# A change to a kernel

A Trainium2 kernel in raw Bass. Each change is traced through the code before it is run; then its result is given, and at the end why.

## The inputs

From the reference program:

~~~python
kernel_name = 'mk_flamingo_gated_d1_seqx_r8_4f330a'
~~~

The reference program's inputs, by name, type and shape:

~~~text
x: float32 [4, 256, 256]
ctx_1024: float32 [4, 64, 128]
mask_BxS2_bf1: bool [4, 64]
g_xattn: float32 [1]
g_ffn: float32 [1]
L0_xattn_Wq: float32 [256, 2048]
L0_xattn_Wk: float32 [128, 1024]
L0_xattn_Wv: float32 [128, 1024]
L0_xattn_Wo: float32 [2048, 256]
L0_ffn_gate_w: float32 [4, 256]
L0_ffn_w1: float32 [4, 512, 256]
L0_ffn_w3: float32 [4, 512, 256]
L0_ffn_w2: float32 [4, 256, 512]
L0_ffn_sw1: float32 [256, 256]
L0_ffn_sw3: float32 [256, 256]
L0_ffn_sw2: float32 [256, 256]
~~~

## The kernel

This version passes the check below. Parts that the changes do not touch are left out, as marked.

~~~python
import math
from contextlib import ExitStack
import concourse.bass as bass
from concourse import mybir
F32 = mybir.dt.float32
F32R = mybir.dt.float32r
BF16 = mybir.dt.bfloat16
I32 = mybir.dt.int32
U32 = mybir.dt.uint32
U8 = mybir.dt.uint8
ALU = mybir.AluOpType
ACT = mybir.ActivationFunctionType
AX = mybir.AxisListType
P = 128
NB, T, D = 4, 256, 256
S, DV = 64, 128
NH, NG, HD = 16, 8, 128
KD = D // P
NT = NB * T // P
TPB = T // P
NE, H, HS = 4, 512, 256
JE, JS = H // P, HS // P
NM = JS + NE * JE
SW = NH * S
KVQ = 2 * HD + 2 * D
UPC = 2 * KD * P
FFC = UPC + D
REG = 2 * SW * KD
NBLK = 2 * NT + NE - 1
NJ = NT
NCOL = NE * NJ + NE - 1
RS = 4
SCALE = float(HD) ** -0.5
EPS = 1e-5
MASKED = 1e30
HALVES = [(0, 4), (4, 8)]
GROUPS = [(0, 4), (4, 8)]
FIRST = (2 * 4 * P - NE * (P - 1) + P - 1) // P
# ... lines 39 to 42 left out
def build(nc, x, ctxT_kv0, mask, gates, kvq, wo, gwT, ffn, ident_c, before_c, out):
    with ExitStack() as ctx:
        def sb(name, shape, dt=F32):
            return ctx.enter_context(nc.sbuf_tensor(name, shape, dt))
        def sem(name):
            return ctx.enter_context(nc.semaphore(name))
        reg = sb("reg", [P, 2 * NB * REG], F32R)
        reg_at = nc.sbuf_base - 2 * NB * REG * 4
        def over(name, at, shape, dt):
            return nc.alloc_sbuf_tensor_at(name, shape, dt, offset=reg_at + at * 4)
# ... lines 53 to 64 left out
        before = sb("before", [P, NE * NE])
# ... lines 66 to 140 left out
        WE = JE * FFC
# ... lines 142 to 160 left out
        VT = probs[:, 1, 0:2 * NB * S].rearrange("p (s n) -> p s n", s=2)
# ... lines 162 to 167 left out
        x2d = nc.dram_tensor("x2d", (NT * P, D), F32, kind="Internal").ap()
        bankP, bankQ, bankR, bankS = [ctx.enter_context(nc.psum_tensor(f"bank{c}", [P, 2, 512], F32)) for c in "PQRS"]
# ... lines 170 to 220 left out
        def by_head(ap):
            return ap.rearrange("p (h s) -> p h s", s=S)
# ... lines 223 to 284 left out
        def _(pe):
# ... lines 286 to 341 left out
            def scores(n):
# ... lines 343 to 345 left out
                scores_half(n, 1).then_inc(sc_ps, 1)
            def turn_p(n, q):
                if q == 0:
                    pe.wait_ge(p_ok, n + 1)
                for g in range(NG // 2):
                    c = (q * NG // 2 + g) * P
                    mm = pe.transpose(bankR[:, q, g * P:(g + 1) * P], probs[:, n % 2, c:c + P], ident[:, :])
                mm.then_inc(pt_ps, 1)
            def attend(n, q):
                if q == 0:
                    wait(pe, x1_ok, n if n < NT - 3 else NT - 3 if n == NT - 1 else 0)
                    if n == NT - 3:
                        pe.wait_ge(sub_ok, NT - 1)
                pe.wait_ge(pt_lo, n * 2 + q + 1)
                for g in range(q * NG // 2, (q + 1) * NG // 2):
                    mm = split3(pe, pv_acc[n], PT_hi[:, g, :], PT_lo[:, g, :], VO_hi[:, n // TPB, g, :], VO_lo[:, n // TPB, g, :],
                                g == 0, g == NG - 1)
                if q == 1:
                    mm.then_inc(pv_ps, 1)
            def attend_and_turn(n):
                for q in range(2):
                    attend(n, q)
                    if n + 1 < NT:
                        turn_p(n + 1, q)
                    if q == 0 and n >= 2:
                        gate_logits(n - 2)
            def turn_x2(n):
                pe.wait_ge(xn2_ok, n + 1)
                wait(pe, lg_rd, n)
                for k in range(KD):
                    mm = pe.transpose(turn_ps[:, k * P:(k + 1) * P], xn2[:, n % 2, k * P:(k + 1) * P], ident[:, :])
                mm.then_inc(x2_ps, 1)
            def gate_logits(n):
                pe.wait_ge(x2_lo, n + 1)
                for k in range(KD):
                    for i, half in enumerate((xT_hi, xT_lo)):
                        mm = pe.matmul(turn_ps[:, 0:2 * NE], half[:, k, cols(n)], gw[:, k, :], start=k + i == 0, stop=k + i == KD)
                mm.then_inc(lg_ps, 1)
            def shared_up(n):
                pe.wait_ge(x2_lo, n + 1)
                wait(pe, s_gate, n - 1)
                mats = "p s (m k n) -> p k m s n"
                for k in range(KD):
                    mm = split3(pe, su_ps[n % 2], xT_hi[:, k, cols(n)], xT_lo[:, k, cols(n)],
                                w_hi[:, :, 0:UPC].rearrange(mats, m=2, k=KD)[:, k], w_lo[:, :, 0:UPC].rearrange(mats, m=2, k=KD)[:, k],
                                k == 0, k == KD - 1)
                mm.then_inc(s_up, 1)
            def shared_turn(n):
                pe.wait_ge(s_gate, n + 1)
                wait(pe, s_lo, n)
                for j in range(JS):
                    mm = pe.transpose(sh_ps[:, j * P:(j + 1) * P], s_hid[:, n % 2, j * P:(j + 1) * P], ident[:, :])
                mm.then_inc(s_ps, 1)
            def shared_down(n):
                pe.wait_ge(s_lo, n + 1)
                wait(pe, s_out, n)
                for j in range(JS):
                    o = slice(j * P, (j + 1) * P)
                    mm = split3(pe, sd_ps, sT_hi[:, n % 2, o], sT_lo[:, n % 2, o], w_hi[:, j, UPC:FFC], w_lo[:, j, UPC:FFC],
                                j == 0, j == JS - 1)
                mm.then_inc(s_dn, 1)
            def places(h):
                t0, t1 = GROUPS[h]
                pe.wait_ge(keep_ok, h + 1)
                if h == 0:
                    pe.wait_ge(made_ok, 2)
                    pe.wait_ge(sub_ok, NT)
                else:
                    pe.wait_ge(tokt_ok, 1)
                pe.matmul(place_ps[h][:, t0:t1, :], earlier[:, :], keep16[:, t0:t1, :], start=True, stop=False, skip_group_check=True)
                for t in range(t1 - 1):
                    a = max(t + 1, t0)
                    pe.matmul(place_ps[h][:, a:t1, :], ones16[:, :], keep16[:, t, :].unsqueeze(1).to_broadcast([P, t1 - a, NE]),
                              start=False, stop=t == t1 - 2, skip_group_check=True)
                for t in range(t1):
                    mm = pe.matmul(count_ps[h], ones16[:, :], keep16[:, t, :], start=False, stop=t == t1 - 1, skip_group_check=True)
                mm.then_inc(place_done, 1)
# ... lines 423 to 433 left out
            def weight_table(h):
# ... lines 435 to 443 left out
                mm.then_inc(wgt_ps, 1)
            def turn_block(i):
                pe.wait_ge(gx_ld[i % 4], 16 * (i // 4 + 1))
                if i == 0:
                    pe.wait_ge(lg_rd, NT)
                wait(pe, g_lo, i)
                for k in range(KD):
                    mm = pe.transpose(turn_ps[:, k * P:(k + 1) * P], x_blk[:, i % 4, k * P:(k + 1) * P], ident[:, :])
                mm.then_inc(g_ps, 1)
            def expert_of(i):
                if i in (0, FIRST):
                    pe.wait_ge(list_ok, 1 if i == 0 else 2)
                return pe.value_load(exp_of[0:1, i:i + 1], min_val=0, max_val=NE - 1)
# ... lines 457 to 474 left out
                mm.then_inc(h_ps, 1)
            def down_block(i, e):
                pe.wait_ge(h_lo, i + 1)
                wait(pe, y_ok, i)
                hi = e_hi[:, bass.ds(e, 1), :].rearrange("p a (j c) -> p (a j) c", c=FFC)
                lo = e_lo[:, bass.ds(e, 1), :].rearrange("p a (j c) -> p (a j) c", c=FFC)
                for j in range(JE):
                    o = slice(j * P, (j + 1) * P)
                    mm = split3(pe, y_acc, hT_hi[:, i % 2, o], hT_lo[:, i % 2, o], hi[:, j, UPC:FFC], lo[:, j, UPC:FFC],
                                j == 0, j == JE - 1)
                mm.then_inc(y_ps, 1)
            keys_values(0, 0, 0)
            heads(0)
            with pe.Fori(1, NG // 2 - 1) as it:
                heads(it)
            pe.wait_ge(const_ld, 80)
            it = NG // 2 - 1
            keys_values(NG - 1, 1, it)
            query_side(NG - 2, 0)
            output_side(NG - 2, 0, it)
            query_side(NG - 1, 1)
            turn_x(0)
            output_side(NG - 1, 1, it)
            pe.wait_ge(onerow_ok, 1)
            pe.wait_ge(bias_ok, 1)
            pe.wait_ge(kv_sb, NG)
            pe.wait_ge(a_lo, 2 * NG)
            pe.wait_ge(xt_lo, 1)
            scores_half(0, 0).then_inc(sc_half, 1)
            scores_half(0, 1).then_inc(sc_ps, 1)
            turn_x(1)
            scores(1)
            scores(2)
            pe.wait_ge(vo_lo, 2 * NG)
            turn_p(0, 0)
            turn_p(0, 1)
            turn_x(2)
            scores(3)
            attend_and_turn(0)
            pe.wait_ge(xt_lo, 3)
            turn_x(3)
            scores(4)
            attend_and_turn(1)
            pe.wait_ge(xt_lo, 4)
            turn_x2(0)
            pe.wait_ge(gwlo_ok, 1)
            for n in range(2, 5):
                scores(n + 3)
                attend_and_turn(n)
                turn_x2(n - 1)
            attend_and_turn(5)
            turn_x2(4)
            attend_and_turn(6)
            turn_x2(5)
            attend(7, 0)
            gate_logits(5)
            places(0)
            pe.wait_ge(wf_lo, JS)
            pe.wait_ge(x1_ok, NT - 2)
            shared_up(0)
            attend(7, 1)
            turn_x2(6)
            pe.wait_ge(x1_ok, NT - 1)
            shared_up(1)
            shared_turn(0)
            gate_logits(6)
            shared_up(2)
            shared_turn(1)
            turn_x2(7)
            pe.wait_ge(settled, 1)
            shared_down(0)
            shared_up(3)
            gate_logits(7)
            shared_turn(2)
            shared_down(1)
            shared_up(4)
            shared_turn(3)
            shared_down(2)
            token_table(0)
            shared_up(5)
            shared_turn(4)
            shared_down(3)
            shared_up(6)
            shared_turn(5)
            shared_down(4)
            shared_up(7)
            shared_turn(6)
            shared_down(5)
            places(1)
            e = [expert_of(0)]
            shared_turn(7)
            turn_block(0)
            shared_down(6)
            pe.wait_ge(wf_lo, NM)
            for i in range(NBLK):
                if i + 1 < NBLK:
                    turn_block(i + 1)
                up_block(i, e[i])
                if i == 0:
                    shared_down(7)
                    pe.wait_ge(s_out, NT)
                if i + 1 < NBLK:
                    e.append(expert_of(i + 1))
                if 0 < i < NBLK - 1:
                    turn_hidden(i - 1)
                if 1 < i < NBLK - 1:
                    down_block(i - 2, e[i - 2])
                if i == 1:
                    weight_table(0)
                if i == 2:
                    token_table(1)
                if i == 5:
                    weight_table(1)
                if i == NBLK - 2:
                    down_block(NBLK - 3, e[NBLK - 3])
                    turn_hidden(NBLK - 2)
            down_block(NBLK - 2, e[NBLK - 2])
            turn_hidden(NBLK - 1)
            down_block(NBLK - 1, e[NBLK - 1])
        @block.scalar
        def _(act):
            def split_wq(g, s, n):
                act.wait_ge(kvq_ld[s], (n + 1) * 16)
                wait(act, a_ps, (g - 1) * 2)
                act.copy(w_hi[:, s, 0:2 * D], raw_kvq[:, s, 2 * HD:KVQ]).then_inc(wq_hi, 1)
            def split_k(g, s):
                act.wait_ge(kv_ps, g + 1)
                act.copy(KT_hi[:, s, :], bankP[:, s, 0:NB * S]).then_inc(k_hi, 1)
            def evict_query_side(g):
                for hh in range(2):
                    act.wait_ge(a_ps, g * 2 + hh + 1)
                    act.copy(A_hi[:, :, :, bass.ds(g * 2 * S + hh * S, S)],
                             bankQ[:, hh, :].rearrange("p (k b s) -> p k b s", k=KD, b=NB)).then_inc(a_hi, 1)
            def evict_output_side(g):
                for pair in range(2):
                    act.wait_ge(vo_ps, g * 2 + pair + 1)
                    act.copy(VO_hi[:, pair * 2:pair * 2 + 2, bass.ds(g, 1), :].rearrange("p b a n -> p b (a n)"),
                             bankR[:, pair, :].rearrange("p (b n) -> p b n", b=2)).then_inc(vo_hi, 1)
            def heads(it):
                g = it * 2
                split_wq(g + 1, 1, it)
                split_k(g + 1, 1)
                evict_query_side(g)
                evict_output_side(g)
                split_wq(g + 2, 0, it + 1)
                split_k(g + 2, 0)
                evict_query_side(g + 1)
                evict_output_side(g + 1)
            def normal_x(b):
                wait(act, xt_ps, b)
                for n in range(b * TPB, (b + 1) * TPB):
                    act.activation(xn0[:, n % TPB, :], xtile(n), ACT.Identity, bias=mrneg[:, n:n + 1],
                                   scale=rstd[:, n:n + 1]).then_inc(xn_ok, 1)
            def split_x(b):
                act.wait_ge(xt_ps, b + 1)
                act.copy(xT_hi[:, :, b * TPB * P:(b + 1) * TPB * P].rearrange("p k (t n) -> p t k n", n=P),
                         turn_ps.rearrange("p (t k n) -> p t k n", t=TPB, k=KD)).then_inc(xt_hi, 1)
            def exponent(n):
                act.wait_ge(sub_ok, n + 1)
                act.activation(probs[:, n % 2, :], probs[:, n % 2, :], ACT.Exp, scale=SCALE).then_inc(exp_ok, 1)
            def split_p(n, q):
                act.wait_ge(pt_ps, n * 2 + q + 1)
                act.copy(PT_hi[:, q * NG // 2:(q + 1) * NG // 2, :],
                         bankR[:, q, :].rearrange("p (g n) -> p g n", n=P)).then_inc(pt_hi, 1)
            def normal_x2(n):
                act.wait_ge(mrneg2_ok, n + 1)
                if n >= 2:
                    act.wait_ge(x2_ps, n - 1)
                    act.wait_ge(x2_st[n % 2], 16 * (n // 2))
                act.activation(xn2[:, n % 2, :], xtile(n), ACT.Identity, bias=mrneg2[:, n:n + 1], scale=rstd2[:, n:n + 1]).then_inc(xn2_ok, 1)
            def split_x2(n):
                act.wait_ge(x2_ps, n + 1)
                act.copy(xT_hi[:, :, cols(n)], turn_ps[:, 0:D].rearrange("p (k n) -> p k n", k=KD)).then_inc(x2_hi, 1)
            def split_w(m):
                s = (m + 2) % RS
                act.wait_ge(ffn_ld[s], (m // RS + 1) * 16)
                if m < JS:
                    act.wait_ge(a_ps, 2 * NG)
                    to = w_hi[:, m, :]
                else:
                    e, j = divmod(m - JS, JE)
                    act.wait_ge(*((sc_ps, 2 * TPB + e * TPB) if e < NE - 1 else (pv_ps, 2 * TPB)))
                    if e == NE - 2:
                        act.wait_ge(pv_ps, TPB)
                    to = e_hi[:, e, j * FFC:(j + 1) * FFC]
                act.copy(to, raw[:, s, :]).then_inc(wf_hi, 1)
            def shared_silu(n):
                act.wait_ge(s_up, n + 1)
                wait(act, s_ps, n - 1)
                act.activation(s_hid[:, n % 2, :], su_ps[n % 2][:, 0:HS], ACT.Silu).then_inc(s_silu, 1)
            def shared_split(n):
                act.wait_ge(s_ps, n + 1)
                wait(act, s_dn, n - 1)
                act.copy(sT_hi[:, n % 2, :], sh_ps).then_inc(s_hi, 1)
            def shared_out(n):
                act.wait_ge(s_dn, n + 1)
                wait(act, xf_ok, n - 1)
                act.activation(s_y[:, n % 2, :], sd_ps, ACT.Copy, scale=tg[:, 1:2]).then_inc(s_out, 1)
            def split_block(i):
                act.wait_ge(g_ps, i + 1)
                wait(act, u_ps, 2 * (i - 1))
                act.copy(gT_hi[:, i % 2, :], turn_ps[:, 0:D]).then_inc(g_hi, 1)
# ... lines 677 to 680 left out
            def split_hidden(i):
                act.wait_ge(h_ps, i + 1)
                wait(act, y_ps, i - 1)
                act.copy(hT_hi[:, i % 2, :], hid_ps).then_inc(h_hi, 1)
            def column_of(i):
                if i in (0, FIRST):
                    act.wait_ge(list_ok, 1 if i == 0 else 2)
                return act.value_load(col[0:1, i:i + 1], min_val=0, max_val=(NE * NJ if i < FIRST else NCOL) - 1)
            def out_block(i, c):
                act.wait_ge(y_ps, i + 1)
                if i in (0, FIRST):
                    act.wait_ge(wgt_ok, 1 if i == 0 else 2)
                wait(act, y_add, 16 * (i - 3))
                act.activation(y_blk[:, i % 4, :], y_acc, ACT.Copy,
                               scale=(wgt_first if i < FIRST else wgt_tab)[:, bass.ds(c, 1)]).then_inc(y_ok, 1)
            split_wq(0, 0, 0)
            split_k(0, 0)
            heads(0)
            act.wait_ge(const_ld, 80)
            act.activation(tg[:, :], gates_sb[:, :], ACT.Tanh).then_inc(tg_ok, 1)
            act.copy(gw[:, :, 0:NE], gw_sb[:, :].rearrange("p (k e) -> p k e", k=KD)).then_inc(gwhi_ok, 1)
            with act.Fori(1, NG // 2 - 1) as it:
                heads(it)
            act.wait_ge(mrneg_ok, 1)
            normal_x(0)
            split_wq(NG - 1, 1, NG // 2 - 1)
            split_k(NG - 1, 1)
            evict_query_side(NG - 2)
            evict_output_side(NG - 2)
            evict_query_side(NG - 1)
            split_x(0)
            evict_output_side(NG - 1)
            normal_x(1)
            split_w(0)
            for hf, ready, done in ((0, sub_half, exp_half), (1, sub_ok, exp_ok)):
                act.wait_ge(ready, 1)
                act.activation(first_tile[:, hf, :], first_tile[:, hf, :], ACT.Exp, scale=SCALE).then_inc(done, 1)
                if hf == 0:
                    split_x(1)
            split_w(1)
            exponent(1)
            act.wait_ge(mrneg_ok, 2)
            normal_x(2)
            split_p(0, 0)
            split_p(0, 1)
            split_x(2)
            exponent(2)
            normal_x(3)
            split_w(2)
            split_p(1, 0)
            split_w(3)
            split_p(1, 1)
            split_x(3)
            exponent(3)
            split_w(4)
            normal_x2(0)
            split_w(5)
            split_p(2, 0)
            for n in range(2, 6):
                split_p(n, 1)
                split_x2(n - 2)
                exponent(n + 2)
                split_w(2 * n + 2)
                normal_x2(n - 1)
                split_w(2 * n + 3)
                split_p(n + 1, 0)
            split_p(6, 1)
            split_x2(4)
            split_w(14)
            normal_x2(5)
            split_p(7, 0)
            split_w(15)
            split_p(7, 1)
            act.wait_ge(lsub_ok, 1)
            t1 = GROUPS[0][1]
            act.activation(lexp[:, 0:t1, :], lsub[:, 0:t1, :], ACT.Exp).then_inc(lexp_ok, 1)
            act.activation(warm[:, :], mhalf[:, 0:1], ACT.Silu)
            split_x2(5)
            normal_x2(6)
            shared_silu(0)
            split_w(16)
            split_x2(6)
            shared_silu(1)
            normal_x2(7)
            shared_split(0)
            shared_silu(2)
            split_x2(7)
            shared_split(1)
            split_w(17)
            for n in range(3, NT):
                shared_out(n - 3)
                shared_silu(n)
                shared_split(n - 1)
            shared_out(NT - 3)
            shared_split(NT - 1)
            split_block(0)
            shared_out(NT - 2)
            c = [column_of(0)]
            for i in range(NBLK):
                if i + 1 < NBLK:
                    split_block(i + 1)
                silu_block(i)
                if i == 0:
                    shared_out(NT - 1)
                if 0 < i < NBLK - 1:
                    split_hidden(i - 1)
                if 1 < i < NBLK - 1:
                    out_block(i - 2, c[i - 2])
                if i + 1 < NBLK:
                    c.append(column_of(i + 1))
                if i == NBLK - 2:
                    out_block(NBLK - 3, c[NBLK - 3])
                    split_hidden(NBLK - 2)
            out_block(NBLK - 2, c[NBLK - 2])
            split_hidden(NBLK - 1)
            out_block(NBLK - 1, c[NBLK - 1])
        @block.vector
        def _(dve):
            def split_kv(g, s):
                dve.wait_ge(k_hi, g + 1)
                dve.tensor_tensor(KT_lo[:, s, :], bankP[:, s, 0:NB * S], KT_hi[:, s, :].bitcast(F32), ALU.subtract)
                wait(dve, vo_ps, (g - 1) * 2)
                dve.tensor_copy(VT[:, s, :], bankP[:, s, NB * S:]).then_inc(kv_sb, 1)
            def evict_query_side(g):
                for hh in range(2):
                    dve.wait_ge(a_hi, g * 2 + hh + 1)
                    o = bass.ds(g * 2 * S + hh * S, S)
                    dve.tensor_tensor(A_lo[:, :, :, o], bankQ[:, hh, :].rearrange("p (k b s) -> p k b s", k=KD, b=NB),
                                      A_hi[:, :, :, o].bitcast(F32), ALU.subtract).then_inc(a_lo, 1)
            def evict_output_side(g):
                for pair in range(2):
                    dve.wait_ge(vo_hi, g * 2 + pair + 1)
                    dve.tensor_tensor(VO_lo[:, pair * 2:pair * 2 + 2, bass.ds(g, 1), :].rearrange("p b a n -> p b (a n)"),
                                      bankR[:, pair, :].rearrange("p (b n) -> p b n", b=2),
                                      VO_hi[:, pair * 2:pair * 2 + 2, bass.ds(g, 1), :].rearrange("p b a n -> p b (a n)").bitcast(F32),
                                      ALU.subtract).then_inc(vo_lo, 1)
            def heads(it, between=lambda: None):
                g = it * 2
                split_kv(g + 1, 1)
                evict_query_side(g)
                evict_output_side(g)
                between()
                split_kv(g + 2, 0)
                evict_query_side(g + 1)
                evict_output_side(g + 1)
            def mask_row():
                dve.wait_ge(const_ld, 80)
# ... lines 828 to 840 left out
            def maximum(n):
                dve.wait_ge(sc_ps, n + 1)
                dve.tensor_reduce(mx[:, n % 2, :], by_head_ps(n), AX.X, ALU.max).then_inc(mx_ok, 1)
# ... lines 844 to 848 left out
            def denominator(n):
                dve.wait_ge(exp_ok, n + 1)
                dve.tensor_reduce(den[:, n % 2, :], by_head(probs[:, n % 2, :]), AX.X, ALU.add).then_inc(den_ok, 1)
            def reciprocal(n):
                dve.wait_ge(den_ok, n + 1)
                wait(dve, p_ok, n - 1)
                dve.reciprocal(rcp[:, n % 2, :], den[:, n % 2, :]).then_inc(rcp_ok, 1)
            def finish_x(h):
# ... lines 857 to 863 left out
                dve.tensor_scalar(vare[:, t0:t1], by_tile[:, :, 1], EPS, None, ALU.add).then_inc(vare_ok, 1)
            def split_p(n, q):
                dve.wait_ge(pt_hi, n * 2 + q + 1)
                o = slice(q * NG // 2, (q + 1) * NG // 2)
                dve.tensor_tensor(PT_lo[:, o, :], bankR[:, q, :].rearrange("p (g n) -> p g n", n=P),
                                  PT_hi[:, o, :].bitcast(F32), ALU.subtract).then_inc(pt_lo, 1)
            def add_attention(n):
                dve.wait_ge(pv_ps, n + 1)
                b = n // TPB
                dve.scalar_tensor_tensor(xtile(n), pv_acc[n], tga[:, b:b + 1], xtile(n), ALU.mult, ALU.add).then_inc(x1_ok, 1)
            def statistics(n):
                dve.wait_ge(x1_ok, n + 1)
                dve.bn_stats(stats2[:, n * 6:n * 6 + 6], xtile(n)).then_inc(st2, 1)
            def aggregate(n):
                dve.wait_ge(st2, n + 1)
                dve.bn_aggr(mv2[:, n * 2:n * 2 + 2], stats2[:, n * 6:n * 6 + 6]).then_inc(mv2_ok, 1)
            def split_x2(n):
                dve.wait_ge(x2_hi, n + 1)
                dve.tensor_tensor(xT_lo[:, :, cols(n)], turn_ps[:, 0:D].rearrange("p (k n) -> p k n", k=KD),
                                  xT_hi[:, :, cols(n)].bitcast(F32), ALU.subtract).then_inc(x2_lo, 1)
            def read_logits(n):
                dve.wait_ge(lg_ps, n + 1)
                dve.tensor_reduce(logits[:, n, :], turn_ps[:, 0:2 * NE].rearrange("p (i e) -> p e i", i=2), AX.X, ALU.add).then_inc(lg_rd, 1)
            def shared_gate(n):
                dve.wait_ge(s_silu, n + 1)
                dve.tensor_tensor(s_hid[:, n % 2, :], su_ps[n % 2][:, HS:2 * HS], s_hid[:, n % 2, :], ALU.mult).then_inc(s_gate, 1)
            def shared_split(n):
                dve.wait_ge(s_hi, n + 1)
                dve.tensor_tensor(sT_lo[:, n % 2, :], sh_ps, sT_hi[:, n % 2, :].bitcast(F32), ALU.subtract).then_inc(s_lo, 1)
            def choose(h):
                t0, t1 = GROUPS[h]
                k, nt = h * 10, t1 - t0
                lg = logits[:, t0:t1, :]
                def pairs(ap):
                    return ap[:, t0:t1, :].rearrange("p t (e j) -> p t e j", e=NE)
                dve.wait_ge(lg_rd, t1)
                dve.wait_ge(made_ok, 2)
                dve.tensor_reduce(lmax[:, t0:t1], lg, AX.X, ALU.max).then_inc(route, 1)
                dve.tensor_tensor(pairs(gt), lg.unsqueeze(2).to_broadcast([P, nt, NE, NE]),
                                  lg.unsqueeze(3).to_broadcast([P, nt, NE, NE]), ALU.is_gt).then_inc(route, 1)
                dve.tensor_tensor(pairs(eq), lg.unsqueeze(2).to_broadcast([P, nt, NE, NE]),
                                  lg.unsqueeze(3).to_broadcast([P, nt, NE, NE]), ALU.is_equal).then_inc(route, 1)
                dve.wait_ge(route, k + 1)
                dve.tensor_tensor(lsub[:, t0:t1, :], lg, lmax[:, t0:t1].unsqueeze(2).to_broadcast([P, nt, NE]),
                                  ALU.subtract).then_inc(lsub_ok, 1)
                dve.wait_ge(route, k + 3)
                dve.tensor_tensor(eq[:, t0:t1, :], eq[:, t0:t1, :], before[:, :].unsqueeze(1).to_broadcast([P, nt, NE * NE]),
                                  ALU.mult).then_inc(route, 1)
                dve.wait_ge(route, k + 4)
                dve.tensor_tensor(gt[:, t0:t1, :], gt[:, t0:t1, :], eq[:, t0:t1, :], ALU.add).then_inc(route, 1)
                dve.wait_ge(route, k + 5)
                dve.tensor_reduce(rank[:, t0:t1, :], pairs(gt), AX.X, ALU.add).then_inc(route, 1)
                dve.wait_ge(route, k + 6)
                dve.tensor_scalar(keep16[:, t0:t1, :], rank[:, t0:t1, :], 2.0, None, ALU.is_lt).then_inc(keep_ok, 1)
                dve.tensor_scalar(rest[:, t0:t1, :], rank[:, t0:t1, :], 2.0, None, ALU.is_ge).then_inc(wpart, 1)
                dve.tensor_scalar(keep[:, t0:t1, :], rank[:, t0:t1, :], 2.0, tg[:, 1:2], ALU.is_lt, ALU.mult).then_inc(wpart, 1)
                dve.wait_ge(wpart, h * 3 + 1)
                dve.tensor_tensor(rest[:, t0:t1, :], rest[:, t0:t1, :], from_end[:, t0:t1].unsqueeze(2).to_broadcast([P, nt, NE]),
                                  ALU.mult).then_inc(wpart, 1)
            def settle(h):
                t0, t1 = GROUPS[h]
                a, z = t0 * NE, t1 * NE
                k = h * 10 + 6
                dve.wait_ge(place_done, h + 1)
                dve.wait_ge(wpart, h * 3 + 3)
                dve.tensor_tensor(place[:, a:z].rearrange("p (t e) -> p t e", e=NE), place_ps[h][:, t0:t1, :], rest[:, t0:t1, :],
                                  ALU.add).then_inc(route, 1)
                dve.tensor_scalar(count_i[:, :], count_ps[h], float(h * (P - 1)), None, ALU.add).then_inc(settled, 1)
                dve.wait_ge(route, k + 1)
                dve.tensor_scalar(slot[:, a:z], place[:, a:z], P - 1, None, ALU.bitwise_and).then_inc(route, 1)
                dve.tensor_scalar(blk[:, a:z], place[:, a:z], 7, None, ALU.logical_shift_right).then_inc(route, 1)
            def spots(h, t0, t1):
                a, z = t0 * NE, t1 * NE
                dve.wait_ge(route, h * 10 + 9)
                dve.tensor_tensor(spot[:, a:z, :], iota_j[:, :].unsqueeze(1).to_broadcast([P, z - a, P]),
                                  slot[:, a:z].unsqueeze(2).to_broadcast([P, z - a, P]), ALU.is_equal).then_inc(spot_ok, 1)
            def select(h):
# ... lines 941 to 946 left out
                dve.tensor_tensor(sel[:, a:z, :, :], hit[:, a:z, :].unsqueeze(2).to_broadcast([P, n, 2, NJ]),
                                  val[:, a:z, 0:2].unsqueeze(3).to_broadcast([P, n, 2, NJ]), ALU.mult).then_inc(sel_ok, 1)
            def weigh(h):
                t0, t1 = GROUPS[h]
                a, z = t0 * NE, t1 * NE
                n, k = z - a, 6 + h * 5
                dve.wait_ge(lexp_ok, h + 1)
                dve.tensor_reduce(lsum[:, t0:t1], lexp[:, t0:t1, :], AX.X, ALU.add).then_inc(wpart, 1)
                dve.wait_ge(wpart, k + 1)
                dve.reciprocal(lrcp[:, t0:t1], lsum[:, t0:t1]).then_inc(wpart, 1)
                dve.wait_ge(wpart, k + 2)
                dve.tensor_tensor(lexp[:, t0:t1, :], lexp[:, t0:t1, :], lrcp[:, t0:t1].unsqueeze(2).to_broadcast([P, t1 - t0, NE]),
                                  ALU.mult).then_inc(wpart, 1)
                dve.wait_ge(wpart, k + 3)
                dve.tensor_tensor(comb[:, a:z].rearrange("p (t e) -> p t e", e=NE), lexp[:, t0:t1, :], keep[:, t0:t1, :],
                                  ALU.mult).then_inc(wpart, 1)
                dve.wait_ge(wpart, k + 4)
                dve.tensor_copy(val[:, a:z, 2], comb[:, a:z]).then_inc(wpart, 1)
                dve.wait_ge(wpart, k + 5)
                dve.tensor_tensor(cres[:, a:z], comb[:, a:z], val[:, a:z, 2], ALU.subtract).then_inc(comb_ok, 1)
                dve.wait_ge(comb_ok, h * 3 + 1)
                dve.tensor_copy(val[:, a:z, 3], cres[:, a:z]).then_inc(comb_ok, 1)
                dve.wait_ge(comb_ok, h * 3 + 2)
                dve.tensor_tensor(val[:, a:z, 4], cres[:, a:z], val[:, a:z, 3], ALU.subtract).then_inc(comb_ok, 1)
                dve.wait_ge(comb_ok, h * 3 + 3)
                dve.tensor_tensor(selw[:, a:z, :, :], hit[:, a:z, :].unsqueeze(2).to_broadcast([P, n, 3, NJ]),
                                  val[:, a:z, 2:5].unsqueeze(3).to_broadcast([P, n, 3, NJ]), ALU.mult).then_inc(selw_ok, 1)
            def list_first():
                dve.wait_ge(settled, 1)
                dve.tensor_scalar(nblk[:, :], count_i[:, :], 7, None, ALU.logical_shift_right).then_inc(lists, 1)
                dve.wait_ge(lists, 1)
                dve.tensor_tensor_scan(blk_end[:, 1:], ones4[:, :], nblk[:, :], 0.0, ALU.mult, ALU.add).then_inc(lists, 1)
                dve.wait_ge(lists, 2)
                dve.tensor_scalar(full_end[:, 1:], blk_end[:, 1:], float(FIRST), None, ALU.min).then_inc(lists, 1)
                dve.wait_ge(lists, 3)
                dve.tensor_tensor(taken[:, 0:NE], full_end[:, 1:], full_end[:, 0:NE], ALU.subtract).then_inc(lists, 1)
                dve.tensor_tensor(past[:, 0:FIRST, :], iota_i[:, 0:FIRST].unsqueeze(2).to_broadcast([P, FIRST, NE]),
                                  full_end[:, 1:].unsqueeze(1).to_broadcast([P, FIRST, NE]), ALU.is_ge).then_inc(lists, 1)
                dve.wait_ge(lists, 4)
                dve.tensor_scalar(skip[:, :], taken[:, 0:NE], -1.0, float(NJ), ALU.mult, ALU.add).then_inc(lists, 1)
                dve.tensor_tensor(ahead[:, :], taken[:, 1:], taken[:, 0:NE], ALU.subtract).then_inc(lists, 1)
                list_end(0, FIRST, 0.0, 7)
# ... lines 989 to 1022 left out
            def tokens_of(i):
                c = dve.value_load(col[0:1, i:i + 1], min_val=0, max_val=NCOL - 1)
                dve.tensor_copy(tok[:, i:i + 1], tok_tab[:, bass.ds(c, 1)]).then_inc(tok_ok, 1)
            def split_block(i):
                dve.wait_ge(g_hi, i + 1)
                dve.tensor_tensor(gT_lo[:, i % 2, :], turn_ps[:, 0:D], gT_hi[:, i % 2, :].bitcast(F32), ALU.subtract).then_inc(g_lo, 1)
# ... lines 1029 to 1032 left out
            def split_hidden(i):
                dve.wait_ge(h_hi, i + 1)
                dve.tensor_tensor(hT_lo[:, i % 2, :], hid_ps, hT_hi[:, i % 2, :].bitcast(F32), ALU.subtract).then_inc(h_lo, 1)
# ... lines 1036 to 1064 left out
                h = by_half[hf]
                dve.wait_ge(ready, 1)
                dve.tensor_reduce(mx[:, 0, h], by_head_ps(0)[:, h, :], AX.X, ALU.max).then_inc(mx_done, 1)
                dve.wait_ge(mx_done, 1)
                dve.tensor_tensor(by_head(first_tile[:, hf, :]), by_head_ps(0)[:, h, :],
                                  mx[:, 0, h].unsqueeze(2).to_broadcast([P, NH // 2, S]), ALU.subtract).then_inc(sub_done, 1)
            split_x(1)
            for hf, ready in ((0, exp_half), (1, exp_ok)):
                dve.wait_ge(ready, 1)
                ins = dve.tensor_reduce(den[:, 0, by_half[hf]], by_head(first_tile[:, hf, :]), AX.X, ALU.add)
            ins.then_inc(den_ok, 1)
            dve.wait_ge(tg_ok, 1)
            dve.wait_ge(prep, 3)
            dve.tensor_scalar(tga[:, :], anyvalid[:, :], tg[:, 0:1], None, ALU.mult)
            reciprocal(0)
            maximum(1)
            dve.wait_ge(gwhi_ok, 1)
            dve.tensor_tensor(gw[:, :, NE:], gw_sb[:, :].rearrange("p (k e) -> p k e", k=KD), gw[:, :, 0:NE].bitcast(F32), ALU.subtract).then_inc(gwlo_ok, 1)
            less_max(1)
            maximum(2)
            denominator(1)
            reciprocal(1)
            less_max(2)
            split_p(0, 0)
            split_p(0, 1)
            split_x(2)
            maximum(3)
            denominator(2)
            reciprocal(2)
            split_p(1, 0)
            less_max(3)
            split_p(1, 1)
            split_x(3)
            add_attention(0)
            statistics(0)
            aggregate(0)
            maximum(4)
            denominator(3)
            reciprocal(3)
            split_p(2, 0)
            for n in range(2, 6):
                add_attention(n - 1)
                less_max(n + 2)
                split_p(n, 1)
                split_x2(n - 2)
                statistics(n - 1)
                aggregate(n - 1)
                if n + 3 < NT:
                    maximum(n + 3)
                denominator(n + 2)
                reciprocal(n + 2)
                split_p(n + 1, 0)
                read_logits(n - 2)
            split_p(6, 1)
            split_x2(4)
            add_attention(5)
            statistics(5)
            aggregate(5)
            split_p(7, 0)
            choose(0)
            read_logits(4)
            split_p(7, 1)
            add_attention(6)
            statistics(6)
            aggregate(6)
            split_x2(5)
            settle(0)
            shared_gate(0)
            read_logits(5)
            add_attention(7)
            statistics(7)
            aggregate(7)
            list_first()
            split_x2(6)
            spots(0, 0, 2)
            shared_gate(1)
            shared_split(0)
            read_logits(6)
            spots(0, 2, 4)
            shared_gate(2)
            shared_split(1)
            split_x2(7)
            select(0)
            shared_gate(3)
            read_logits(7)
            shared_split(2)
            shared_gate(4)
            shared_split(3)
            read_tokens(0)
            tokens_of(0)
            tokens_of(1)
            shared_gate(5)
            shared_split(4)
            tokens_of(2)
            tokens_of(3)
            shared_gate(6)
            shared_split(5)
            tokens_of(4)
            choose(1)
            shared_gate(7)
            shared_split(6)
            settle(1)
            shared_split(7)
            split_block(0)
            spots(1, 4, 6)
            for i in range(NBLK):
                if i + 1 < NBLK:
                    split_block(i + 1)
                gate_block(i)
                if i == 0:
                    weigh(0)
                    spots(1, 6, 8)
                if 0 < i < NBLK - 1:
                    split_hidden(i - 1)
                if i == NBLK - 2:
                    split_hidden(NBLK - 2)
                if i == 1:
                    select(1)
                    list_rest()
                if i == 2:
                    read_weights(0)
                    read_tokens(1)
                    tokens_of(FIRST)
                    tokens_of(FIRST + 1)
                if i == 3:
                    weigh(1)
                if i == 5:
                    read_weights(1)
                if i > 2 and i + FIRST - 1 < NBLK:
                    tokens_of(i + FIRST - 1)
            split_hidden(NBLK - 1)
        @block.gpsimd
        def _(pool):
            def split_wq(g, s):
                pool.wait_ge(wq_hi, g + 1)
                pool.tensor_tensor(w_lo[:, s, 0:2 * D], raw_kvq[:, s, 2 * HD:KVQ], w_hi[:, s, 0:2 * D].bitcast(F32),
                                   ALU.subtract).then_inc(wq_lo, 1)
            def finish_x(h):
                t0, t1 = HALVES[h]
                pool.wait_ge(vare_ok, h + 1)
                pool.tensor_tensor(rstd[:, t0:t1], vare[:, t0:t1], mhalf[:, t0:t1], ALU.pow).then_inc(rstd_ok, 1)
                pool.wait_ge(rstd_ok, h + 1)
                pool.tensor_tensor(mrneg[:, t0:t1], mneg[:, t0:t1], rstd[:, t0:t1], ALU.mult).then_inc(mrneg_ok, 1)
            def normal_p(n):
                pool.wait_ge(rcp_ok, n + 1)
                pool.tensor_tensor(by_head(probs[:, n % 2, :]), by_head(probs[:, n % 2, :]),
                                   rcp[:, n % 2, :].unsqueeze(2).to_broadcast([P, NH, S]), ALU.mult).then_inc(p_ok, 1)
            def scale_x2(n):
                pool.wait_ge(mv2_ok, n + 1)
                pool.tensor_scalar(vare2[:, n:n + 1], mv2[:, n * 2 + 1:n * 2 + 2], EPS, None, ALU.add).then_inc(vare2_ok, 1)
                pool.wait_ge(vare2_ok, n + 1)
                pool.tensor_tensor(rstd2[:, n:n + 1], vare2[:, n:n + 1], mhalf[:, n:n + 1], ALU.pow).then_inc(rstd2_ok, 1)
                pool.wait_ge(rstd2_ok, n + 1)
                pool.tensor_scalar(mrneg2[:, n:n + 1], mv2[:, n * 2:n * 2 + 1], -1.0, rstd2[:, n:n + 1], ALU.mult, ALU.mult).then_inc(mrneg2_ok, 1)
            def split_w(m):
                pool.wait_ge(wf_hi, m + 1)
                if m < JS:
                    lo, hi = w_lo[:, m, :], w_hi[:, m, :]
                else:
                    e, j = divmod(m - JS, JE)
                    lo, hi = (w[:, e, j * FFC:(j + 1) * FFC] for w in (e_lo, e_hi))
                pool.tensor_tensor(lo, raw[:, (m + 2) % RS, :], hi.bitcast(F32), ALU.subtract).then_inc(wf_lo, 1)
            def raise_e(h):
                t0, t1 = GROUPS[h]
                pool.wait_ge(lsub_ok, h + 1)
                pool.tensor_tensor(lexp[:, t0:t1, :], euler[:, t0 * NE:t1 * NE].rearrange("p (t e) -> p t e", e=NE),
                                   lsub[:, t0:t1, :], ALU.pow).then_inc(lexp_ok, 1)
            def add_shared(n):
                pool.wait_ge(s_out, n + 1)
                pool.tensor_tensor(xtile(n), xtile(n), s_y[:, n % 2, :], ALU.add).then_inc(xf_ok, 1)
            def gather(i):
                if i in (0, FIRST):
                    for s in range(2):
                        pool.wait_ge(x2_st[s], 32 if i == 0 else 64)
                pool.wait_ge(tok_ok, i + 1)
                wait(pool, g_ps, i - 3)
                pool.indirect_dma_start(out=x_blk[:, i % 4, :], out_offset=None, in_=x2d[:, :],
                                        in_offset=bass.IndirectOffsetOnAxis(ap=tok[:, i:i + 1], axis=0),
                                        bounds_check=NT * P - 1).then_inc(gx_ld[i % 4], 16)
            def scatter(i):
                pool.wait_ge(y_ok, i + 1)
                if i == 0:
                    pool.wait_ge(base_st, 16 * NT)
                wait(pool, y_add, 16 * i)
                pool.indirect_dma_start(out=out[:, :], out_offset=bass.IndirectOffsetOnAxis(ap=tok[:, i:i + 1], axis=0),
                                        in_=y_blk[:, i % 4, :], in_offset=None, bounds_check=NT * P - 1,
                                        compute_op=ALU.add).then_inc(y_add, 16)
            pool.memset(ones16[:, :], 1.0).then_inc(made_ok, 1)
            pool.iota(iota_j[:, :], [[1, P]], base=0, channel_multiplier=0, allow_small_or_imprecise_dtypes=True)
            pool.iota(iota_i[:, :], [[1, NBLK]], base=0, channel_multiplier=0, allow_small_or_imprecise_dtypes=True)
            pool.iota(from_end[:, :], [[-P, NT]], base=NT * P - 1, channel_multiplier=-1, allow_small_or_imprecise_dtypes=True)
            pool.iota(val[:, :, 0], [[0, NT * NE]], base=0, channel_multiplier=1, allow_small_or_imprecise_dtypes=True)
            pool.iota(val[:, :, 1], [[P, NT], [0, NE]], base=0, channel_multiplier=0, allow_small_or_imprecise_dtypes=True)
            pool.iota(tok_tab[:, NE * NJ:], [[0, NE - 1]], base=0, channel_multiplier=1)
            pool.wait_ge(made_ok, 1)
            pool.affine_select(earlier[:, :], ones16[:, :], [[1, P]], ALU.is_gt, 0.0, base=0, channel_multiplier=-1).then_inc(made_ok, 1)
            for s in range(2):
                split_wq(s, s)
            pool.wait_ge(mhalf_ok, 1)
            for s in range(2):
                split_wq(2 + s, s)
            finish_x(0)
            with pool.Fori(2, NG // 2) as it:
                for s in range(2):
                    split_wq(it * 2 + s, s)
            finish_x(1)
            split_w(0)
            normal_p(0)
            split_w(1)
            normal_p(1)
            normal_p(2)
            split_w(2)
            scale_x2(0)
            normal_p(3)
            split_w(3)
            for n in range(2, 6):
                split_w(2 * n)
                scale_x2(n - 1)
                split_w(2 * n + 1)
                normal_p(n + 2)
            split_w(12)
            scale_x2(5)
            split_w(13)
            split_w(14)
            scale_x2(6)
            split_w(15)
            scale_x2(7)
            split_w(16)
            split_w(17)
            for n in range(3):
                add_shared(n)
            for n in range(3, NT):
                gather(n - 3)
                add_shared(n)
            raise_e(1)
            for i in range(NBLK):
                scatter(i)
                if i == 0:
                    gather(FIRST)
                if i + FIRST + 1 < NBLK:
                    gather(i + FIRST + 1)
def kernel(x, ctx_1024, mask_BxS2_bf1, g_xattn, g_ffn, L0_xattn_Wq, L0_xattn_Wk, L0_xattn_Wv, L0_xattn_Wo,
           L0_ffn_gate_w, L0_ffn_w1, L0_ffn_w3, L0_ffn_w2, L0_ffn_sw1, L0_ffn_sw3, L0_ffn_sw2):
    import numpy as np
    import concourse.bacc as bacc
    from concourse import mybir as _mybir
    from concourse.bass_utils import run_bass_kernel_spmd
    a = np.asarray
    kv = [a(w).reshape(DV, NG, HD).transpose(1, 0, 2) for w in (L0_xattn_Wk, L0_xattn_Wv)]
    ctxT = a(ctx_1024).transpose(2, 0, 1).reshape(DV, NB * S)
    wqT = a(L0_xattn_Wq).reshape(D, NG, 2, HD).transpose(1, 3, 2, 0).reshape(NG, HD, 2 * D)
    wo = a(L0_xattn_Wo).reshape(NG, 2, HD, D).transpose(0, 2, 1, 3).reshape(NG, HD, 2 * D)
    def hidden_tiles(w1, w3, w2):
        n = w1.shape[0] // P
        ups = [w.reshape(n, P, KD, P).transpose(0, 3, 2, 1).reshape(n, P, KD * P) for w in (w1, w3)]
        return np.concatenate(ups + [w2.T.reshape(n, P, D)], axis=2)
    tiles = [hidden_tiles(a(L0_ffn_sw1), a(L0_ffn_sw3), a(L0_ffn_sw2))]
    tiles += [hidden_tiles(a(L0_ffn_w1)[e], a(L0_ffn_w3)[e], a(L0_ffn_w2)[e]) for e in range(NE)]
    e, j = np.meshgrid(np.arange(NE), np.arange(NE), indexing="ij")
    arrays = {
        "x": a(x).reshape(NB * T, D),
        "ctxT_kv0": np.concatenate([ctxT, kv[0][0], kv[1][0]], axis=1),
        "mask": np.broadcast_to(a(mask_BxS2_bf1).view(np.uint8).reshape(1, NB * S), (P, NB * S)),
        "gates": np.broadcast_to(np.concatenate([a(g_xattn), a(g_ffn)]).reshape(1, 2), (P, 2)),
        "kvq": np.concatenate(kv + [wqT], axis=2),
        "wo": wo,
        "gwT": a(L0_ffn_gate_w).reshape(NE, KD, P).transpose(2, 1, 0).reshape(P, KD * NE),
        "ffn": np.concatenate(tiles, axis=0),
        "ident": np.eye(P, dtype=np.float32),
        "before": np.broadcast_to((j < e).astype(np.float32).reshape(1, NE * NE), (P, NE * NE)),
    }
    nc = bacc.Bacc("TRN2", target_bir_lowering=False, num_devices=1)
    feed, args = {}, []
    for name, v in arrays.items():
        v = np.ascontiguousarray(v)
        feed[f"{name}_dram"] = v
        args.append(nc.dram_tensor(f"{name}_dram", v.shape, _mybir.dt.from_np(v.dtype), kind="ExternalInput").ap())
    out = nc.dram_tensor("out_dram", (NB * T, D), F32, kind="ExternalOutput").ap()
# ... lines 1343 to 1346 left out
~~~

## The check

Each version is built for the chip and then run in the instruction-level simulator with its race detector on. The run must end, and the outputs must be finite and agree with the reference within bounds. A version can fail by a data race, a semaphore race, a deadlock, NaN or inf, wrong values, a read of memory that it has not written, or a refusal by the build. The simulator fills memory that was never written with NaN and refuses most reads of bytes that still belong to an earlier tile.

## Change 1, to the kernel above

~~~diff
--- before.py
+++ after.py
@@ -523,30 +523,34 @@
                 attend_and_turn(n)
                 turn_x2(n - 1)
             attend_and_turn(5)
+            attend(6, 0)
             turn_x2(4)
-            attend_and_turn(6)
+            turn_p(7, 0)
+            attend(6, 1)
+            turn_p(7, 1)
+            places(0)
+            attend(7, 0)
+            gate_logits(4)
+            attend(7, 1)
             turn_x2(5)
-            attend(7, 0)
-            gate_logits(5)
-            places(0)
             pe.wait_ge(wf_lo, JS)
             pe.wait_ge(x1_ok, NT - 2)
             shared_up(0)
-            attend(7, 1)
-            turn_x2(6)
+            gate_logits(5)
             pe.wait_ge(x1_ok, NT - 1)
             shared_up(1)
+            turn_x2(6)
             shared_turn(0)
+            shared_up(2)
             gate_logits(6)
-            shared_up(2)
             shared_turn(1)
-            turn_x2(7)
             pe.wait_ge(settled, 1)
             shared_down(0)
             shared_up(3)
-            gate_logits(7)
+            turn_x2(7)
             shared_turn(2)
             shared_down(1)
+            gate_logits(7)
             shared_up(4)
             shared_turn(3)
             shared_down(2)
@@ -560,10 +564,9 @@
             shared_up(7)
             shared_turn(6)
             shared_down(5)
-            places(1)
             e = [expert_of(0)]
+            turn_block(0)
             shared_turn(7)
-            turn_block(0)
             shared_down(6)
             pe.wait_ge(wf_lo, NM)
             for i in range(NBLK):
@@ -572,6 +575,7 @@
                 up_block(i, e[i])
                 if i == 0:
                     shared_down(7)
+                    places(1)
                     pe.wait_ge(s_out, NT)
                 if i + 1 < NBLK:
                     e.append(expert_of(i + 1))
@@ -736,7 +740,7 @@
             normal_x2(0)
             split_w(5)
             split_p(2, 0)
-            for n in range(2, 6):
+            for n in range(2, 5):
                 split_p(n, 1)
                 split_x2(n - 2)
                 exponent(n + 2)
@@ -744,36 +748,46 @@
                 normal_x2(n - 1)
                 split_w(2 * n + 3)
                 split_p(n + 1, 0)
+            split_p(5, 1)
+            split_x2(3)
+            exponent(7)
+            split_p(6, 0)
+            normal_x2(4)
             split_p(6, 1)
+            split_w(12)
+            split_p(7, 0)
             split_x2(4)
-            split_w(14)
-            normal_x2(5)
-            split_p(7, 0)
-            split_w(15)
+            split_w(13)
             split_p(7, 1)
             act.wait_ge(lsub_ok, 1)
             t1 = GROUPS[0][1]
             act.activation(lexp[:, 0:t1, :], lsub[:, 0:t1, :], ACT.Exp).then_inc(lexp_ok, 1)
             act.activation(warm[:, :], mhalf[:, 0:1], ACT.Silu)
+            normal_x2(5)
             split_x2(5)
+            split_w(14)
+            shared_silu(0)
             normal_x2(6)
-            shared_silu(0)
+            split_w(15)
+            shared_silu(1)
+            split_x2(6)
+            shared_split(0)
+            normal_x2(7)
+            shared_silu(2)
+            shared_split(1)
             split_w(16)
-            split_x2(6)
-            shared_silu(1)
-            normal_x2(7)
-            shared_split(0)
-            shared_silu(2)
+            shared_out(0)
+            shared_silu(3)
             split_x2(7)
-            shared_split(1)
+            shared_split(2)
             split_w(17)
-            for n in range(3, NT):
+            for n in range(4, NT):
                 shared_out(n - 3)
                 shared_silu(n)
                 shared_split(n - 1)
             shared_out(NT - 3)
+            split_block(0)
             shared_split(NT - 1)
-            split_block(0)
             shared_out(NT - 2)
             c = [column_of(0)]
             for i in range(NBLK):
@@ -1113,41 +1127,41 @@
                     maximum(n + 3)
                 denominator(n + 2)
                 reciprocal(n + 2)
+                read_logits(n - 2)
                 split_p(n + 1, 0)
-                read_logits(n - 2)
+            add_attention(5)
             split_p(6, 1)
+            choose(0)
+            split_p(7, 0)
             split_x2(4)
-            add_attention(5)
             statistics(5)
             aggregate(5)
-            split_p(7, 0)
-            choose(0)
-            read_logits(4)
             split_p(7, 1)
             add_attention(6)
             statistics(6)
             aggregate(6)
-            split_x2(5)
             settle(0)
-            shared_gate(0)
-            read_logits(5)
+            read_logits(4)
             add_attention(7)
             statistics(7)
             aggregate(7)
-            list_first()
+            split_x2(5)
+            shared_gate(0)
+            spots(0, 0, 2)
+            read_logits(5)
+            shared_gate(1)
             split_x2(6)
-            spots(0, 0, 2)
-            shared_gate(1)
             shared_split(0)
-            read_logits(6)
             spots(0, 2, 4)
             shared_gate(2)
+            read_logits(6)
             shared_split(1)
-            split_x2(7)
             select(0)
             shared_gate(3)
+            split_x2(7)
+            shared_split(2)
             read_logits(7)
-            shared_split(2)
+            list_first()
             shared_gate(4)
             shared_split(3)
             read_tokens(0)
@@ -1160,19 +1174,19 @@
             shared_gate(6)
             shared_split(5)
             tokens_of(4)
-            choose(1)
             shared_gate(7)
             shared_split(6)
-            settle(1)
+            split_block(0)
+            weigh(0)
             shared_split(7)
-            split_block(0)
-            spots(1, 4, 6)
             for i in range(NBLK):
                 if i + 1 < NBLK:
                     split_block(i + 1)
                 gate_block(i)
                 if i == 0:
-                    weigh(0)
+                    choose(1)
+                    settle(1)
+                    spots(1, 4, 6)
                     spots(1, 6, 8)
                 if 0 < i < NBLK - 1:
                     split_hidden(i - 1)
@@ -1272,23 +1286,27 @@
             normal_p(0)
             split_w(1)
             normal_p(1)
+            split_w(2)
             normal_p(2)
-            split_w(2)
+            split_w(3)
             scale_x2(0)
             normal_p(3)
-            split_w(3)
-            for n in range(2, 6):
-                split_w(2 * n)
+            split_w(4)
+            for n in range(2, 5):
+                split_w(2 * n + 1)
                 scale_x2(n - 1)
-                split_w(2 * n + 1)
+                split_w(2 * n + 2)
                 normal_p(n + 2)
+            split_w(11)
+            scale_x2(4)
+            normal_p(7)
             split_w(12)
+            split_w(13)
             scale_x2(5)
-            split_w(13)
+            scale_x2(6)
             split_w(14)
-            scale_x2(6)
+            scale_x2(7)
             split_w(15)
-            scale_x2(7)
             split_w(16)
             split_w(17)
             for n in range(3):
~~~

### Trace

1. The diff, hunk by hunk.
- PE, tail of attention: attend(6), turn_p(7), turn_x2(4..7), places(0), gate_logits(4..7) reordered. Touches bankR, turn_ps, pv_acc, place_ps/count_ps, and x2_ps, lg_ps, pv_ps, place_done.
- PE, before the block loop: places(1) leaves; turn_block(0) goes ahead of shared_turn(7).
- PE, block loop i == 0: places(1) enters after shared_down(7).
- ACT: the n loop ends at 4; split_w(12..16), normal_x2, split_x2, shared_silu/split/out and split_block(0) reordered. Touches raw slots, turn_ps, xn2, s_hid, sT_hi.
- DVE, tail: read_logits, choose(0), split_x2, settle(0), spots and list_first reordered. Touches route, wpart, lists, turn_ps.
- DVE, end of prelude: choose(1), settle(1), spots(1, 4, 6) go to i == 0; weigh(0) goes before shared_split(7).
- Pool: split_w, scale_x2 and normal_p reordered.

2. bankR under the split attend(6). `turn_p(7, 0)` overwrites half 0. The PE passes `attend(6, 0)` first, with `pt_lo >= 6*2+0+1 = 13`, so both reads of half 0 for tile 6 are finished. `turn_p(7, 1)` follows `attend(6, 1)`, which waits for 14. turn_p(7, 0) itself waits `p_ok >= 8`. Both halves are covered.

3. Does turn_x2(4) between them stall anything? It waits `xn2_ok >= 5` and lg_rd 4. ACT runs normal_x2(4) after split_p(6, 0); that needs mrneg2_ok 5 from pool scale_x2(4), which needs mv2_ok 5 from aggregate(4), in the DVE trip n=5. read_logits(3) is in the same trip, and gate_logits(3) sits in attend_and_turn(5). turn_p(6, *) was issued in attend_and_turn(5). No cycle there.

4. turn_ps reuse. The PE order is turn_x2(4), gate_logits(4), turn_x2(5), gate_logits(5), turn_x2(6), gate_logits(6), turn_x2(7), gate_logits(7), turn_block(0). Each gate_logits(n) waits `x2_lo >= n+1`, each turn_x2(n) waits for lg_rd n, and turn_block(0) waits `lg_rd >= NT`. DVE keeps split_x2(n) before read_logits(n) for n = 4..7. The chain holds.

5. places(0) before attend(7, 0). It waits keep_ok 1, made_ok 2, sub_ok 8. keep_ok 1 comes from choose(0), which needs `lg_rd >= 4`, given by read_logits(3) in trip n=5. DVE has add_attention(5) ahead of it, waiting `pv_ps >= 6`, met by attend(5, 1). split_p(6, 1) needs pt_hi 14, from ACT's split_p(6, 1), which needs turn_p(6, 1), issued in attend_and_turn(5). So it is reachable. The addresses of place_ps and count_ps are left out, so their bank sharing cannot be judged; nothing printed shows a clash.

6. ACT and pool weight tiles. ACT trips n=2..4 issue split_w(6..11), then 12, 13, 14, 15, 16, 17. Pool issues 4, then (5,6), (7,8), (9,10), then 11, 12..17. Both remain in ascending order, so `wf_hi >= m+1` names the right tile. split_w(14) has e=3 and waits `pv_ps >= 4`, already met. Pool split_w(11) needs wf_hi 12, given before ACT's exponent(7); pool normal_p(7) needs rcp_ok 8, which follows exponent(7). It advances.

7. DVE route counts. choose(0) gives six increments and settle(0) three, so `route >= 9` opens spots(0). list_first uses `lists` and waits `settled >= 1`; settle(0) precedes it. The body of select is left out, but it still stands before choose(1). PE expert_of(0) needs list_ok 1, and list_first still precedes read_tokens(0), with no PE wait of the prelude before expert_of(0) that comes from list_first. Fine.

8. turn_block(0) before shared_turn(7). It waits gx_ld[0] 16 and lg_rd 8. gather(0) follows add_shared(2) on pool and needs tok_ok 1, from tokens_of(0), which DVE runs after shared_gate(4) and shared_split(3). ACT split_block(0) follows shared_silu(7) and shared_split(6), which need only shared_up(7) and shared_turn(6). Both are issued before turn_block(0), so this closes.

9. The wpart semaphore, since weigh(0) crosses choose(1). Increments by choose(h): `rest` (1), `keep` (2), `rest` times from_end (3). So choose(0) ends at 3. In the version before, choose(1) brought it to 6, and weigh(0) used `k = 6 + h * 5` = 6: its lsum reduce made 7, matching `dve.wait_ge(wpart, k + 1)`. Its five increments reach 11, and weigh(1) has k = 11. The constants account for exactly 3 + 3 + 5, leaving no room for an unseen increment.

10. The same in the new order. The DVE program is ... `shared_split(6)`, `split_block(0)`, `weigh(0)`, `shared_split(7)`, loop; choose(1) comes at i == 0. On entry to weigh(0), wpart = 3. `lexp_ok >= 1` is met by ACT's Exp of lsub. The lsum reduce makes wpart 4. Next is `dve.wait_ge(wpart, 7)`. Can anyone else supply three more? All printed wpart increments are in choose and weigh, on DVE itself. The missing three are choose(1)'s, behind this wait in the same instruction stream. The diff leaves `n, k = z - a, 6 + h * 5` unchanged. The wait is never met.

11. Consequences. `shared_split(7)` never runs, so s_lo stays at 7; the PE stops in shared_down(7) at `s_lo >= 8` if not earlier. split_block(1) and gate_block(0) never run either, ACT stops for want of s_dn 8, and pool stops in add_shared(7) on s_out 8. No engine can release DVE.

12. places(1) in the loop. It waits keep_ok 2 and tokt_ok 1 after up_block(0); choose(1) would follow gate_block(0), which needs only up_block(0) and silu_block(0). That order alone would be sound on progress, while bank placement of place_ps[1] beside the block accumulators is left out. It is never reached.

13. Weighing. The wpart wait of 7 against a reachable 4 is certain on every schedule. Any race from hidden PSUM aliasing around places(0) is only possible and not shown by printed lines. No new operand or dtype appears, so a build refusal has no support. The forecast is that DVE waits for ever in weigh(0), and the run ends in a deadlock.

Verdict before the run: it deadlocks (chance of passing: 2 in 100).

### Result

The version deadlocked.

~~~text
DeadlockException: Deadlock detected!
simulate(): machine quiescent with 17 timeline(s) still parked — deadlock:
  core 0 I-1189: parked on SemWait { wait: SyncWait { sync_type: semaphore, id: 193, ant_name: Some("s_lo"), wait_mode: sem_ge_imm, wait_value: Some(8), wait_reg: None }, receive_overhead_ns: 12 }
  core 0 I-191: parked on SemWait { wait: SyncWait { sync_type: semaphore, id: 196, ant_name: Some("xf_ok"), wait_mode: sem_ge_imm, wait_value: Some(8), wait_reg: None }, receive_overhead_ns: 0 }
  core 0 I-4361: parked on SemWait { wait: SyncWait { sync_type: semaphore, id: 194, ant_name: Some("s_dn"), wait_mode: sem_ge_imm, wait_value: Some(8), wait_reg: None }, receive_overhead_ns: 4 }
  core 0 I-5448: parked on SemWait { wait: SyncWait { sync_type: semaphore, id: 179, ant_name: Some("wpart"), wait_mode: sem_ge_imm, wait_value: Some(7), wait_reg: None }, receive_overhead_ns: 7 }
[cut]
~~~

## Trying a fix

Steps 9 to 11 found it: I-5448 is parked on `wpart` 7 in `weigh(0)`, while `s_lo`, `s_dn` and `xf_ok` 8 follow. Renumbering to 3, 5, 3, 5 keeps the move; `settled` 2 holds `weight_table(0)` behind `settle(1)`, likely implied before by `selw_ok`.

~~~diff
--- before.py
+++ after.py
@@ -585,4 +585,5 @@
                     down_block(i - 2, e[i - 2])
                 if i == 1:
+                    pe.wait_ge(settled, 2)
                     weight_table(0)
                 if i == 2:
@@ -932,5 +933,5 @@
                 dve.tensor_scalar(rest[:, t0:t1, :], rank[:, t0:t1, :], 2.0, None, ALU.is_ge).then_inc(wpart, 1)
                 dve.tensor_scalar(keep[:, t0:t1, :], rank[:, t0:t1, :], 2.0, tg[:, 1:2], ALU.is_lt, ALU.mult).then_inc(wpart, 1)
-                dve.wait_ge(wpart, h * 3 + 1)
+                dve.wait_ge(wpart, h * 8 + 1)
                 dve.tensor_tensor(rest[:, t0:t1, :], rest[:, t0:t1, :], from_end[:, t0:t1].unsqueeze(2).to_broadcast([P, nt, NE]),
                                   ALU.mult).then_inc(wpart, 1)
@@ -940,5 +941,5 @@
                 k = h * 10 + 6
                 dve.wait_ge(place_done, h + 1)
-                dve.wait_ge(wpart, h * 3 + 3)
+                dve.wait_ge(wpart, h * 8 + 3)
                 dve.tensor_tensor(place[:, a:z].rearrange("p (t e) -> p t e", e=NE), place_ps[h][:, t0:t1, :], rest[:, t0:t1, :],
                                   ALU.add).then_inc(route, 1)
@@ -964,5 +965,5 @@
                 t0, t1 = GROUPS[h]
                 a, z = t0 * NE, t1 * NE
-                n, k = z - a, 6 + h * 5
+                n, k = z - a, 3 + h * 8
                 dve.wait_ge(lexp_ok, h + 1)
                 dve.tensor_reduce(lsum[:, t0:t1], lexp[:, t0:t1, :], AX.X, ALU.add).then_inc(wpart, 1)
~~~

The count now runs 3 after `choose(0)`, 8 after `weigh(0)`, 11 after `choose(1)` and 16 after `weigh(1)`, and each printed wait names its own producer. The wait for `settled` 2 closes no cycle, since `settle(1)` needs only `places(1)`, already issued. What remains is hidden: the bank of `place_ps[1]` beside the block loop, and the buffers that `weigh(0)` now writes earlier. A pass is more likely than not. Chance of passing: 72 in 100.

The patched version passed the check.

The pass confirms the renumbering: it cures the deadlock and keeps `weigh(0)` before `choose(1)`. The patched version was not run on a chip. `pe.wait_ge(settled, 2)` is a guess at left-out PSUM placement; no run tested it alone, so it may be surplus order. The forecast's "needs only `places(1)`" is false: `settle(1)` also waits for `wpart` 11 and stands behind `gate_block(0)` and `choose(1)` on DVE.

## Why change 1 failed

A wait for a count whose missing increments all stand later in its own instruction stream never ends. The rule follows from the code. The original kernel was protected by issue order: `choose(1)` in the prelude, `weigh(0)` in the loop, as `6 + h * 5` assumes. A chip would hang too (not run): the Trainium skill's page on debugging hangs lists unsatisfiable semaphore waits as a cause.

The trace in hindsight. Steps 9 and 10 decided it, and the counts for `weigh(0)` in step 10 hold: 3 on entry, 4 after the reduction, 7 wanted. The uncut lines bear out steps 10 and 11, except for the `s_out` wait of Pool in step 11, which is not among them.

Step 8 is false where it says `shared_silu(7)` and `shared_split(6)` "need only shared_up(7) and shared_turn(6)": `shared_split(6)` also calls `wait(act, s_dn, n - 1)`, with 5, and `shared_out(5)`, which waits for `s_dn` 6, stands before `split_block(0)`. Both are served by `shared_down` calls issued before `turn_block(0)`.

Step 7 rested on the left-out bodies of `token_table`, `select` and `list_end`. The doubts over PSUM placement in steps 5 and 12 are settled for the simulator by the patched version, which keeps both placements of `places`, though with the added `settled` wait before `weight_table(0)`.

To carry over. When calls that share one counting semaphore are reordered on an engine, recount every absolute wait constant on that semaphore from the new issue order: here `6 + h * 5` held only with both `choose` calls ahead of `weigh(0)`.
